# A change to a kernel

A Trainium2 kernel in raw Bass. Each change is traced through the code before it is run; then its result is given, and at the end why.

## The inputs

From the reference program:

~~~python
kernel_name = 'mk_decoder_postln_d1_seqx_r4_81aeb2'
~~~

The reference program's inputs, by name, type and shape:

~~~text
x: float32 [8, 112, 256]
ctx_1024: float32 [8, 375, 256]
mask_1x1xSxS2_ik0: int32 [1, 1, 112, 375]
L0_attn_w_qkv: float32 [256, 3072]
L0_attn_w_out: float32 [1024, 256]
L0_attn_b_out: float32 [256]
L0_xattn_Wq: float32 [256, 256]
L0_xattn_bq: float32 [256]
L0_xattn_Wk: float32 [256, 256]
L0_xattn_bk: float32 [256]
L0_xattn_Wv: float32 [256, 256]
L0_xattn_bv: float32 [256]
L0_xattn_Wo: float32 [256, 256]
L0_xattn_bo: float32 [256]
L0_ffn_up: float32 [8, 512, 256]
L0_ffn_gate: float32 [8, 512, 256]
L0_ffn_down: float32 [8, 256, 512]
L0_ffn_router: float32 [8, 256]
L0_ffn_w_up_s: float32 [512, 256]
L0_ffn_w_gate_s: float32 [512, 256]
L0_ffn_w_down_s: float32 [256, 512]
~~~

## The kernel

This version passes the check below. Parts that the changes do not touch are left out, as marked.

~~~python
from contextlib import ExitStack
import concourse.bass as bass
from concourse import mybir
dt = mybir.dt
F32, F32R, BF16, I32, U32 = dt.float32, dt.float32r, dt.bfloat16, dt.int32, dt.uint32
ALU = mybir.AluOpType
ACT = mybir.ActivationFunctionType
AX = mybir.AxisListType
B, S, C = 8, 112, 256
KC = C // 128
H = 16
D1 = 64
INNER = H * D1
G1 = 4
S2 = 375
KT = 3
SK = S2 // KT
D2 = C // H
VP = 32
E, HID = 8, 512
HT = HID // 128
T = B * S
TILE = 128
ROUTED_TILES = (T - E) // TILE + E
EPS = 1e-5
MASKED = 1e30
S2P = S2 + 1
PAIRS_H = H // 2
PARTS_K, PARTS_Q = (0, 1, 0, 1), (0, 0, 1, 1)
STACK_DMAS = len(PARTS_K) * 2
LAG = 3
PT_RING = 8
FEWEST_PAIRS = (T + 2 * TILE - 1) // (2 * TILE)
EXTRA_PAIRS = ROUTED_TILES // 2 - FEWEST_PAIRS
PAIRS = B // 2
def build(nc, a, out):
    ctx = ExitStack()
    with ctx:
        def sb(name, shape, d=F32):
            return ctx.enter_context(nc.sbuf_tensor(name, shape, d))
        def sem(name):
            return ctx.enter_context(nc.semaphore(name))
        def sems(name, n):
            return [sem(f"{name}_{j}") for j in range(n)]
        bank = [ctx.enter_context(nc.psum_tensor(f"bank{j}", [128, 512], F32)) for j in range(8)]
        slots_x = nc.dram_tensor("slots_x", (ROUTED_TILES * TILE, C), F32, kind="Internal").ap()
        slots_y = nc.dram_tensor("slots_y", (ROUTED_TILES * TILE, C), F32, kind="Internal").ap()
        k_parts = nc.dram_tensor("k_parts", (2, 2, C, S2P), F32, kind="Internal").ap()
        q_parts = nc.dram_tensor("q_parts", (2, 2, C, S), F32, kind="Internal").ap()
        ident = sb("ident", [128, 128])
# ... lines 51 to 65 left out
        UG, DN = KC * 2 * HID, HT * C
        ARENA = E * (UG + DN)
        with ExitStack() as upper:
            upper.enter_context(nc.sbuf_tensor("lower_half", [128, ARENA // 2], F32))
            kst = upper.enter_context(nc.sbuf_tensor("kst", [128, 2, PAIRS_H, S2P], F32R))
            qst = upper.enter_context(nc.sbuf_tensor("qst", [128, 2, PAIRS_H, S], F32R))
            p2_more = upper.enter_context(nc.sbuf_tensor("p2_more", [S, 4, S2], F32))
            pT2 = upper.enter_context(nc.sbuf_tensor("pT2", [128, PT_RING, KT, S], F32))
        arena = sb("arena", [128, ARENA])
        top = [0]
        def carve(n):
            top[0] += n
            assert top[0] <= ARENA // 2 or top[0] - n >= ARENA // 2 and top[0] <= ARENA
            return arena[:, top[0] - n:top[0]]
# ... lines 80 to 97 left out
        mid = sb("mid", [128, 1, 2 * KC * S2])
# ... lines 99 to 107 left out
        p2_all = sb("p2", [128, 4 * S2])
# ... lines 109 to 135 left out
        ends = sb("ends", [128, E + 1])
# ... lines 137 to 139 left out
        steps7 = sb("steps7", [128, 7])
        eidx = sb("eidx", [128, E])
        tiles_i = sb("tiles_i", [1, ROUTED_TILES])
        past = sb("past", [1, ROUTED_TILES, E - 1])
        expertf = sb("expertf", [1, ROUTED_TILES])
        expert = sb("expert", [1, ROUTED_TILES], I32)
        taken = sb("taken", [1, EXTRA_PAIRS])
        extraf = sb("extraf", [1, 1])
        extra_i = sb("extra_i", [1, 1], I32)
        xs = sb("xs", [128, 2, C])
        xsT = sb("xsT", [128, 2, KC, 128])
        lgT = mid[0:E, 0, 0:T]
        hr = mid[:, 0, 0:2 * HID].rearrange("p (b n) -> p b n", b=2)
        hrT = sb("hrT", [128, 2, HT, 128])
        gr = p2_all[:, 2 * C:2 * C + HID]
        yr = p2_all[:, 0:2 * C].rearrange("p (b n) -> p b n", b=2)
        ysh = v2_all[0:S, 0:B * C].rearrange("p (b n) -> p b n", b=B)
        ygat = xres
        mv3 = sb("mv3", [S, B, 2])
        st3 = sb("st3", [S, B, 6])
        ve3 = sb("ve3", [S, B])
        rs3 = sb("rs3", [S, B])
# ... lines 162 to 166 left out
        zeroed = sem("zeroed")
# ... lines 168 to 198 left out
        y2, st2, ag2, ve2, rstd2, x2_done, x2_kept = (sem(n) for n in ("y2", "st2", "ag2", "ve2", "rstd2", "x2_done", "x2_kept"))
        x2t_pe, x2t_sb = sem("x2t_pe"), sem("x2t_sb")
        lgt_sb = sem("lgt_sb")
        s_logit, s_route, s_incl, s_eload = sem("s_logit"), sem("s_route"), sem("s_incl"), sem("s_eload")
        sh_gu, sh_g, sh_h, sh_y, sh_ysb = (sem(n) for n in ("sh_gu", "sh_g", "sh_h", "sh_y", "sh_ysb"))
        scattered, gathered = sem("scattered"), sems("gathered", B)
        xs_loaded, ys_stored = sems("xs_loaded", 2), sems("ys_stored", 2)
        xst_pe, xst_sb, gu_pe, g_sb, h_sb, ht_pe, ht_sb, yr_pe, yr_sb = (
            sem(n) for n in ("xst_pe", "xst_sb", "gu_pe", "g_sb", "h_sb", "ht_pe", "ht_sb", "yr_pe", "yr_sb"))
        sum3, stats3, aggr3, ve3s, rstd3, done3, stored = sem("sum3"), sem("stats3"), sem("aggr3"), sem("ve3s"), sem("rstd3"), sem("done3"), sem("stored")
        PE_S1, PE_J1, PE_T1, PE_U1, PE_W1 = bank[0:2], bank[2:4], bank[4], bank[5:7], bank[7]
        PE_S2, PE_T2, PE_V2, PE_M2, PE_J2 = bank[0:3], bank[3:5], bank[5], bank[6], bank[7]
        def head1(g, n):
            return 2 * G1 * (g // 2) + 2 * n + g % 2
        def heads_done(b, h):
            return b * (H // 4) + (h // 4 + 1)
        def over_batches(eng, step):
            for p in range(2):
                step(p, p, 0, p == 0, False)
            with eng.Fori(1, PAIRS - 1) as i:
                for p in range(2):
                    step(i * 2 + p, p, i, False, False)
            for p in range(2):
                step(B - 2 + p, p, PAIRS - 1, False, p == 1)
        def late(b):
            return isinstance(b, int) and b >= B - 2
        def wait_ring(eng, h, b, first):
            if h >= PT_RING:
                eng.wait_ge(pv2, 4 * b + (h - PT_RING) // 4 + 1)
            elif not first:
                eng.wait_ge(pv2, 4 * b + (h + H - PT_RING) // 4 + 1 - 4)
        ROUTE_ONEHOT, ROUTE_SLOTS, ROUTE_EXPERTS = 4, 21, 27
        def routed_pairs(eng):
            eng.wait_ge(s_route, ROUTE_EXPERTS)
            return eng.value_load(extra_i[0:1, 0:1], min_val=0, max_val=EXTRA_PAIRS) + FEWEST_PAIRS
        block = ctx.enter_context(nc.Block())
        @block.sync
        def _(sp):
            sp.dma_start(xT[0], a["xT"][0]).then_inc(xT_loaded[0], 16)
            half = INNER // 2
            for n, start, size in (("v0", 4 * half, half), ("v1", 5 * half, half), ("q", 0, INNER), ("k", INNER, INNER)):
# ... lines 240 to 243 left out
            for j, n in enumerate(("b_out", "bv", "bo")):
                sp.dma_start(rows[:, j, :], a[n].to_broadcast([128, C])).then_inc(w_loaded["small"], 16)
            sp.dma_start(mask_i[:], a["mask"]).then_inc(w_loaded["mask"], 16)
            sp.dma_start(cols[:, 0, :], a["bq"]).then_inc(w_loaded["small"], 16)
# ... lines 248 to 255 left out
            def load_xT(b, p, i):
                sp.wait_ge(proj1[5], b - 1)
                sp.dma_start(xT[p], a["xT"][b]).then_inc(xT_loaded[p], 16)
            with sp.Fori(1, PAIRS) as i:
                for p in range(2):
                    load_xT(i * 2 + p, p, i)
            sp.wait_ge(consts, 3)
            for t in range(ROUTED_TILES):
                sp.dma_start(slots_x[t * TILE:(t + 1) * TILE, :], zeros[:]).then_inc(zeroed, 16)
            for t in range(2 * FEWEST_PAIRS, ROUTED_TILES):
                sp.dma_start(slots_y[t * TILE:(t + 1) * TILE, :], zeros[:]).then_inc(zeroed, 16)
            def load_ctx(b, p):
                sp.wait_ge(v_pe, (b - 2) * KT + KT)
                sp.dma_start(ctxT[:, p], a["ctxT"][b]).then_inc(ctx_loaded[p], 16)
            queries = (PARTS_Q, q_lo, 1, q_stored, q_parts, q_hl, qst, qst_loaded)
            keys = (PARTS_K, k_lo, KC, k_stored, k_parts, k_hl, kst, kst_loaded)
            def store_parts(which, b, p):
                _, split, per_batch, parts_stored, held, src, _, _ = which
                sp.wait_ge(split, b * per_batch + per_batch)
                sp.dma_start(held[p].rearrange("c (m x) n -> x c m n", x=128), src[:].bitcast(F32)).then_inc(parts_stored, 16)
# ... lines 276 to 291 left out
            def stage2(b, p, i, first, last):
# ... lines 293 to 296 left out
                if p == 0:
                    sp.dma_start(ug[:, bass.ds(i, 1)], a["ug"][bass.ds(i, 1)].rearrange("e p k n -> p e k n")).then_inc(w_experts, 16)
                else:
                    sp.dma_start(dn[:, bass.ds(i, 1)], a["dn"][bass.ds(i, 1)].rearrange("e p k n -> p e k n")).then_inc(w_experts, 16)
            store_parts(queries, 0, 0)
            store_parts(keys, 0, 0)
# ... lines 303 to 307 left out
            sp.wait_ge(wout1, B)
            over_batches(sp, stage2)
            sp.wait_ge(pv2, 4 * B)
            for e in range(E // 2, E):
                sp.dma_start(ug[:, e], a["ug"][e]).then_inc(w_experts, 16)
                sp.dma_start(dn[:, e], a["dn"][e]).then_inc(w_experts, 16)
            def load_tile(t, p, first):
                if not first:
                    sp.wait_ge(xst_pe, t - 1)
                sp.dma_start(xs[:, p], slots_x[bass.ds(t * TILE, TILE), :]).then_inc(xs_loaded[p], 16)
            def store_tile(t, p):
                sp.wait_ge(yr_sb, t + 1)
                sp.dma_start(slots_y[bass.ds(t * TILE, TILE), :], yr[:, p]).then_inc(ys_stored[p], 16)
            sp.wait_ge(scattered, 16 * B)
            for p in range(2):
                load_tile(p, p, True)
            pairs = routed_pairs(sp)
            with sp.Fori(0, pairs - 1) as i:
                for p in range(2):
                    load_tile(i * 2 + 2 + p, p, False)
                for p in range(2):
                    store_tile(i * 2 + p, p)
            for p in range(2):
                store_tile(pairs * 2 - 2 + p, p)
            parts = ((0, B // 2), (B // 2, B - 2), (B - 2, B))
            for start, end in parts:
                sp.wait_ge(done3, end)
                sp.dma_start(out[start:end].rearrange("b s c -> s b c"), ygat[:, start:end]).then_inc(stored, 16)
            sp.wait_ge(stored, 16 * len(parts))
        @block.gpsimd
        def _(g):
            g.memset(ident[:], 0.0).then_inc(consts, 1)
            g.memset(minus_half[:], -0.5).then_inc(consts, 1)
            g.memset(zeros[:], 0.0).then_inc(consts, 1)
# ... lines 342 to 362 left out
            def copy_x1(b, p, first):
                g.wait_ge(x1_done, b + 1)
                if not first:
                    g.wait_ge(x1t_pe, b - 1)
                    g.wait_ge(xb2, b - 1)
                g.sem_inc(pause, 1)
                g.tensor_copy(x1c[:, p], xres[:, b]).then_inc(x1c_done, 1)
# ... lines 370 to 389 left out
            def add_bo(b, p):
                g.wait_ge(x1c_done, b + 1)
                if not (isinstance(b, int) and b < 2):
                    g.wait_ge(y2, b - 1)
                g.tensor_tensor(xb[:, p], x1c[:, p], rows[0:S, 2], ALU.add).then_inc(xb2, 1)
# ... lines 395 to 403 left out
            def tail(b, p):
                g.wait_ge(ve2, b + 1)
                g.tensor_tensor(rstd[:, p:p + 1], veps[:, p:p + 1], minus_half[:], ALU.pow).then_inc(rstd2, 1)
                g.wait_ge(x2_done, b + 1)
                g.sem_inc(pause, 1)
                g.tensor_copy(xres[:, b], x2c[:, p]).then_inc(x2_kept, 1)
            add_bo(0, 0)
            copy_x1(2, 0, False)
            split_q(1, False)
            over_batches(g, stage2)
            tail(B - 1, 1)
            g.wait_ge(s_route, ROUTE_SLOTS)
            g.wait_ge(zeroed, 16 * (ROUTED_TILES + 2 * EXTRA_PAIRS))
            g.wait_ge(x2_kept, B)
            for b in range(B):
                g.indirect_dma_start(slots_x, bass.IndirectOffsetOnAxis(slot[:, b:b + 1], 0), xres[:, b], None).then_inc(scattered, 16)
            pairs = routed_pairs(g)
            for p in range(2):
                g.wait_ge(ys_stored[p], pairs * 16)
            g.sem_inc(pause, 1)
            for b in range(B):
                g.indirect_dma_start(ygat[:, b], None, slots_y, bass.IndirectOffsetOnAxis(slot[:, b:b + 1], 0)).then_inc(gathered[b], 16)
            for half in range(2):
                g.wait_ge(ve3s, half + 1)
                cut = slice(4 * half, 4 * half + 4)
                g.tensor_tensor(rs3[:, cut], ve3[:, cut], minus_half[:].to_broadcast([S, 4]), ALU.pow).then_inc(rstd3, 1)
        @block.tensor
        def _(pe):
            def project1(c, b, p, i, first):
                if c == 0:
                    pe.wait_ge(xT_loaded[p], (i + 1) * 16)
                if first and c in (0, 1, 2, 4):
                    pe.wait_ge(w_loaded[("v0", "v1", "q", None, "k")[c]], 16)
                if c >= 2:
                    pe.wait_ge(evac1[c - 2], b + 1)
                elif not first:
                    pe.wait_ge(evac1[c + 4], b)
                J = PE_J1[c % 2]
# ... lines 442 to 452 left out
            def score1(pair, b, p, first):
                pe.wait_ge(evac1[5 if pair else 4], b + 1)
                pe.wait_ge(evac1[3 if pair else 2], b + 1)
                for g in range(2):
                    if pair:
# ... lines 458 to 504 left out
            M = PE_M2
            def turn_x1(b, p, M=PE_M2):
                pe.wait_ge(x1c_done, b + 1)
                for k in range(KC):
                    mm = pe.transpose(M[:, k * S:(k + 1) * S], x1c[:, p, k * 128:(k + 1) * 128], ident[0:S, 0:S])
                mm.then_inc(x1t_pe, 1)
# ... lines 511 to 541 left out
            def first_of_stage2(c):
                J = PE_J1[c % 2]
# ... lines 544 to 624 left out
            def turn_o(b):
                pe.wait_ge(ot2, b + 1)
                for n in range(4):
                    mm = pe.transpose(M[0:S, n * 128:(n + 1) * 128], oT2[:, n, :], ident[:])
                mm.then_inc(on_pe, 1)
            def turn_on(b):
                pe.wait_ge(on_sb, b + 1)
                for k in range(KC):
                    mm = pe.transpose(M[:, k * S:(k + 1) * S], o2[:, k * 128:(k + 1) * 128], ident[0:S, 0:S])
                mm.then_inc(ont_pe, 1)
            def out2(b):
                pe.wait_ge(ont_sb, b + 1)
                for k in range(KC):
                    mm = pe.matmul(M[0:S, 0:C], on2T[:, k, :], wx[:, 3, k, :], start=(k == 0), stop=(k == KC - 1))
                mm.then_inc(wo_pe, 1)
            def turn_x2(b, p):
                pe.wait_ge(x2_done, b + 1)
                for k in range(KC):
                    mm = pe.transpose(M[:, k * S:(k + 1) * S], x2c[:, p, k * 128:(k + 1) * 128], ident[0:S, 0:S])
                mm.then_inc(x2t_pe, 1)
# ... lines 645 to 652 left out
                def turn_x1_next():
                    if isinstance(b, int) and b < 2:
                        pe.wait_ge(q_sb, b + 2)
                    else:
                        pe.wait_ge(x2t_sb, b - 1)
                    turn_x1(b + 2, p)
                def turn_o_prev():
                    if late(b):
                        pe.wait_ge(x2t_sb, b - 1)
                    else:
                        pe.wait_ge(q_sb, b + 3)
                    turn_o(b - 1)
# ... lines 665 to 690 left out
            def logits_t(b, n, bk):
                pe.wait_ge(x2t_sb, b + n)
                for k in range(KC):
                    mm = pe.matmul(bk[0:E, 0:n * S], routerT[:, k, :], x2T[:, k, b * S:(b + n) * S],
                                   start=(k == 0), stop=(k == KC - 1))
                mm.then_inc(s_logit, 1)
            def shared(n, part):
                if part == 0 and n >= 2:
                    pe.wait_ge(sh_h, n - 1)
                grp, m = n // HT, n % HT
                for k in range(KC):
                    mm = pe.matmul(bank[2 + 2 * (n % 2) + part][:, 0:4 * S], ugs[:, k, part * HID + m * 128:part * HID + (m + 1) * 128],
                                   x2T[:, k, grp * 4 * S:(grp + 1) * 4 * S], start=(k == 0), stop=(k == KC - 1))
                mm.then_inc(sh_gu, 1)
            def shared_down(grp):
                pe.wait_ge(sh_h, (grp + 1) * HT)
                for n in range(4):
                    b = grp * 4 + n
                    if b >= 2:
                        pe.wait_ge(sh_ysb, b - 1)
                    for m in range(HT):
                        mm = pe.matmul(bank[6 + b % 2][0:S, 0:C], hTs[:, m, n * S:(n + 1) * S], dns[:, m, :],
                                       start=(m == 0), stop=(m == HT - 1))
                    mm.then_inc(sh_y, 1)
# ... lines 715 to 726 left out
            for b in range(B):
                if b in (0, B - 1):
                    pe.wait_ge(lgt_sb, 2 if b == 0 else 3)
                mm = pe.transpose(bank[6][0:S, b * E:(b + 1) * E], lgT[:, b * S:(b + 1) * S], ident[0:E, 0:E])
            mm.then_inc(s_logit, 1)
# ... lines 732 to 738 left out
                shared(n, 0)
                shared(n, 1)
            shared_down(0)
            for n in (5, 6):
                shared(n, 0)
                shared(n, 1)
            pairs = routed_pairs(pe)
            XB, GB, UB, HB, YB = bank[0], bank[2:4], bank[4:6], bank[1], bank[6]
            def head_tile(t, p, i, first):
                pe.wait_ge(xs_loaded[p], (i + 1) * 16)
                if not first:
                    pe.wait_ge(xst_sb, t)
                for k in range(KC):
                    mm = pe.transpose(XB[:, k * 128:(k + 1) * 128], xs[:, p, k * 128:(k + 1) * 128], ident[:])
                mm.then_inc(xst_pe, 1)
            def gate(t, p, e, early):
                pe.wait_ge(xst_sb, t + 1)
                if not early:
                    pe.wait_ge(h_sb, t - 1)
                for k in range(KC):
                    mm = pe.matmul(GB[p][:, :], xsT[:, p, k, :], arena[:, bass.ds(e[k], HID)], start=(k == 0), stop=(k == KC - 1))
                mm.then_inc(gu_pe, 1)
            def up(t, p, e):
                for k in range(KC):
                    mm = pe.matmul(UB[p][:, :], xsT[:, p, k, :], arena[:, bass.ds(e[KC + k], HID)], start=(k == 0), stop=(k == KC - 1))
                mm.then_inc(gu_pe, 1)
            def turn_h(t, p, first):
                pe.wait_ge(h_sb, t + 1)
                if not first:
                    pe.wait_ge(ht_sb, t)
                for m in range(HT):
                    mm = pe.transpose(HB[:, m * 128:(m + 1) * 128], hr[:, p, m * 128:(m + 1) * 128], ident[:])
                mm.then_inc(ht_pe, 1)
            def down(t, p, e, first):
                pe.wait_ge(ht_sb, t + 1)
                if not first:
                    pe.wait_ge(yr_sb, t)
                else:
                    pe.wait_ge(sh_ysb, B)
                for m in range(HT):
                    mm = pe.matmul(YB[:, 0:C], hrT[:, p, m, :], arena[:, bass.ds(e[m], C)], start=(m == 0), stop=(m == HT - 1))
                mm.then_inc(yr_pe, 1)
            def of_expert(t, offsets):
                e = pe.value_load(expert[0:1, bass.ds(t, 1)], min_val=0, max_val=E - 1)
                return [pe.snap(e * (UG + DN) + o) for o in offsets]
            def gates_ups(t):
                return of_expert(t, [part * HID + k * 2 * HID for part in range(2) for k in range(KC)])
            def downs(t):
                return of_expert(t, [UG + m * C for m in range(HT)])
            last = pairs * 2 - 1
            head_tile(0, 0, 0, True)
            e = gates_ups(0)
            shared(7, 0)
            shared(7, 1)
            pe.wait_ge(w_experts, 32 * E)
            pe.wait_ge(sh_h, 7)
            gate(0, 0, e, True)
            shared_down(1)
            up(0, 0, e)
            head_tile(1, 1, 0, False)
            e, d = gates_ups(1), downs(0)
            gate(1, 1, e, True)
            turn_h(0, 0, True)
            up(1, 1, e)
            head_tile(2, 0, 1, False)
            down(0, 0, d, True)
            def step(t, p, i):
                e = gates_ups(t + 1)
                gate(t + 1, 1 - p, e, False)
                d = downs(t)
                turn_h(t, p, False)
                up(t + 1, 1 - p, e)
                if i is not None:
                    head_tile(t + 2, p, i + 1, False)
                down(t, p, d, False)
            with pe.Fori(0, pairs - 2) as i:
                step(i * 2 + 1, 1, i)
                step(i * 2 + 2, 0, i + 1)
            step(last - 2, 1, pairs - 2)
            step(last - 1, 0, None)
            d = downs(last)
            turn_h(last, 1, False)
            down(last, 1, d, False)
        @block.scalar
        def _(act):
            def evac_v(c, b, p, first):
                act.wait_ge(proj1[c], b + 1)
                if not first:
                    act.wait_ge(pv1[1], b - 1)
                act.activation(v1[p][:, 512 * c:512 * (c + 1)], PE_J1[c][0:S, :], ACT.Copy).then_inc(evac1[c], 1)
            def exps(g, b, first):
                act.wait_ge(max1, b * 4 + (g + 1))
# ... lines 831 to 836 left out
                e.then_inc(exp1[g], 1)
            def evac_o(half, b, p, early):
                act.wait_ge(pv1[half], b + 1)
                if half == 0 and not early:
                    act.wait_ge(wout1, b - 1)
                act.activation(oT1[p][:, 4 * half:4 * half + 4, :],
                               PE_U1[half][:, 0:4 * S].rearrange("p (k n) -> p k n", k=4), ACT.Copy).then_inc(ot1[half], 1)
            def evac_k(m, b, first, J=PE_J2):
                act.wait_ge(k_pe, b * KC + (m + 1))
                if m == 0 and not first:
                    act.wait_ge(k_stored, b * 16)
                act.activation(k_hl[:, 0, m, 0:S2], J[:, 0:S2], ACT.Identity, bias=cols[:, 1, m:m + 1]).then_inc(k_hi, 1)
            def turn_evac(kind, b, p, M=PE_M2):
                if kind == "x1":
                    act.wait_ge(x1t_pe, b + 1)
                    act.activation(x1T[:], M[:, 0:KC * S].rearrange("p (k n) -> p k n", k=KC), ACT.Copy).then_inc(x1t_sb, 1)
                if kind == "on":
                    act.wait_ge(ont_pe, b + 1)
                    act.activation(on2T[:], M[:, 0:KC * S].rearrange("p (k n) -> p k n", k=KC), ACT.Copy).then_inc(ont_sb, 1)
                if kind == "x2":
                    act.wait_ge(x2t_pe, b + 1)
                    act.activation(x2T[:, :, bass.ds(b * S, S)], M[:, 0:KC * S].rearrange("p (k n) -> p k n", k=KC),
                                   ACT.Copy).then_inc(x2t_sb, 1)
            for c in range(2):
                evac_v(c, 0, 0, True)
# ... lines 862 to 879 left out
            def exps2(h, b):
                act.wait_ge(max2[h % 4], heads_done(b, h))
                act.activation(p2[h % 8], p2[h % 8], ACT.Exp, bias=nm2[:, h:h + 1], scale=-1.0).then_inc(exp2[h % 4], 1)
            def evac_pt(h, b, first):
                act.wait_ge(turn2[h % 4], heads_done(b, h))
                wait_ring(act, h, b, first)
                act.activation(pT2[0:SK, h % PT_RING], PE_T2[h % 2][0:SK, 0:KT * S].rearrange("p (k n) -> p k n", k=KT),
                               ACT.Copy).then_inc(pt2[h % 4], 1)
            turn_evac("x1", 1, 1)
            for m in range(KC):
# ... lines 890 to 911 left out
            def evac_logits(n, b0, b1, bk):
                act.wait_ge(s_logit, n)
                act.activation(lgT[:, b0 * S:b1 * S], bk[0:E, 0:(b1 - b0) * S], ACT.Copy).then_inc(lgt_sb, 1)
            def shared_silu(n):
                act.wait_ge(sh_gu, 2 * n + 1)
                if n >= 1:
                    act.wait_ge(sh_h, n)
                act.activation(gs[:], bank[2 + 2 * (n % 2)][:, 0:4 * S], ACT.Silu).then_inc(sh_g, 1)
            evac_logits(1, 0, 4, bank[0])
            turn_evac("on", B - 1, 1)
            evac_logits(2, 4, B - 1, bank[1])
            shared_silu(0)
            turn_evac("x2", B - 1, 1)
            for n in range(1, 2 * HT):
                shared_silu(n)
            def tile_ahead(t, p):
                act.wait_ge(gu_pe, t * 2 + 3)
                act.wait_ge(h_sb, t + 1)
                act.activation(gr[:], bank[2 + 1 - p][:], ACT.Silu).then_inc(g_sb, 1)
                act.wait_ge(ht_pe, t + 1)
                act.activation(hrT[:, p], bank[1][:].rearrange("p (k n) -> p k n", k=HT), ACT.Copy).then_inc(ht_sb, 1)
            pairs = routed_pairs(act)
            act.wait_ge(gu_pe, 1)
            act.wait_ge(sh_h, 2 * HT)
            act.activation(gr[:], bank[2][:], ACT.Silu).then_inc(g_sb, 1)
            tile_ahead(0, 0)
            with act.Fori(0, pairs - 1) as i:
                tile_ahead(i * 2 + 1, 1)
                tile_ahead(i * 2 + 2, 0)
            act.wait_ge(ht_pe, pairs * 2)
            act.activation(hrT[:, 1], bank[1][:].rearrange("p (k n) -> p k n", k=HT), ACT.Copy).then_inc(ht_sb, 1)
        @block.vector
        def _(v):
            def evac_qk(c, b, p, first):
                v.wait_ge(proj1[c], b + 1)
                if not first:
                    v.wait_ge(scores1[3], b - 1)
                dst = (qT if c < 4 else kT)[p][:, 4 * (c % 2):4 * (c % 2) + 4, :]
                v.tensor_scalar(dst, PE_J1[c % 2][:, 0:4 * S].rearrange("p (k n) -> p k n", k=4),
                                D1 ** -0.5 if c < 4 else 1.0, None, ALU.mult).then_inc(evac1[c], 1)
            def rowmax(g, b, first):
                v.wait_ge(scores1[g], b + 1)
                if not first:
                    v.wait_ge(exp1[g], b)
                v.tensor_reduce(nm1[:, G1 * g:G1 * g + G1], PE_S1[g % 2][0:S, 0:G1 * S].rearrange("p (k n) -> p k n", k=G1),
                                AX.X, ALU.max, negate=True).then_inc(max1, 1)
            def normalise(g, b):
                c = slice(G1 * g, G1 * g + G1)
                v.wait_ge(exp1[g], b + 1)
                v.reciprocal(rc1[:, c], rs1[:, c]).then_inc(rcp1, 1)
                v.wait_ge(rcp1, b * 4 + (g + 1))
                v.tensor_tensor(p1[g], p1[g], rc1[:, c].unsqueeze(2).to_broadcast([S, G1, S]), ALU.mult).then_inc(norm1, 1)
            def evac_pt(g, b, first):
                v.wait_ge(turn1, b * 4 + (g + 1))
                if not first:
                    v.wait_ge(pv1[g // 2], b)
                v.tensor_copy(pT1[g], PE_T1[0:S, 0:G1 * S].rearrange("p (k n) -> p k n", k=G1)).then_inc(pt1, 1)
            def layernorm_a(src, done, added, b, p, sy, ss, sa, sv):
# ... lines 970 to 977 left out
                v.wait_ge(sa, b + 1)
                v.tensor_scalar(veps[:, p:p + 1], mv[:, p, 1:2], EPS, None, ALU.add).then_inc(sv, 1)
            def ln1_a(b, p):
                layernorm_a(PE_W1[0:S, 0:C], wout1, xb1, b, p, y1, st1, ag1, ve1)
            def ln1_b(b, p):
                v.wait_ge(rstd1, b + 1)
                v.tensor_scalar(xres[:, b], ybuf[:, p], mv[:, p, 0:1], rstd[:, p:p + 1], ALU.subtract, ALU.mult).then_inc(x1_done, 1)
            def mask_bias():
                v.wait_ge(w_loaded["mask"], 16)
                v.tensor_scalar(mask0[:], mask_i[:], 0.0, None, ALU.is_equal).then_inc(prep, 1)
                v.wait_ge(prep, 1)
                v.tensor_reduce(allm[:], mask0[:], AX.X, ALU.min).then_inc(prep, 1)
                v.wait_ge(prep, 2)
                v.tensor_scalar(anym[:], allm[:], -1.0, 1.0, ALU.mult, ALU.add).then_inc(prep, 1)
                v.wait_ge(prep, 3)
                v.wait_ge(consts, 6)
                v.tensor_scalar(anyw[:], ones[:], anym[:], None, ALU.mult).then_inc(prep, 1)
                v.tensor_scalar(bias[:], mask0[:], anym[:], MASKED, ALU.mult, ALU.mult).then_inc(prep, 1)
            def query_scale():
                v.wait_ge(q_any, 1)
                v.tensor_scalar(qscale[:], PE_W1[:, 0:S], -D2 ** -0.5, None, ALU.mult).then_inc(prep, 1)
# ... lines 999 to 1006 left out
            def split_k(m, b, J=PE_J2):
                v.wait_ge(k_hi, b * KC + (m + 1))
                v.scalar_tensor_tensor(out=k_hl[:, 1, m, 0:S2], in0=J[:, 0:S2], scalar=cols[:, 1, m:m + 1],
                                       in1=k_hl[:, 0, m, 0:S2].bitcast(F32), op0=ALU.add, op1=ALU.subtract).then_inc(k_lo, 1)
            def evac_v(t, b, p, first, J=PE_J2):
                v.wait_ge(v_pe, b * KT + (t + 1))
                if not first and t == 0:
                    v.wait_ge(pv2, 4 * b - 4)
                v.tensor_tensor(v2[:, p, t, :, 0:D2], J[0:SK, 0:C].rearrange("p (h d) -> p h d", h=H),
                                rows[0:SK, 1, :].rearrange("p (h d) -> p h d", h=H), ALU.add).then_inc(v_sb, 1)
# ... lines 1017 to 1072 left out
            def evac_pt2(h, b, first):
                v.wait_ge(turn2[h % 4], heads_done(b, h))
                wait_ring(v, h, b, first)
                v.tensor_copy(pT2[0:SK, h % PT_RING], PE_T2[h % 2][0:SK, 0:KT * S].rearrange("p (k n) -> p k n", k=KT)).then_inc(pt2[h % 4], 1)
            def evac_ot(b, first):
                v.wait_ge(pv2, 4 * b + 4)
                if not first:
                    v.wait_ge(on_pe, b)
                v.tensor_copy(oT2[:], PE_V2[:, 0:4 * S].rearrange("p (k n) -> p k n", k=4)).then_inc(ot2, 1)
# ... lines 1082 to 1088 left out
            def ln2_a(b, p):
                layernorm_a(PE_M2[0:S, 0:C], wo_pe, xb2, b, p, y2, st2, ag2, ve2)
            def ln2_b(b, p, early):
                v.wait_ge(rstd2, b + 1)
                if not early:
                    v.wait_ge(x2t_pe, b - 1)
                    v.wait_ge(x2_kept, b - 1)
                v.tensor_scalar(x2c[:, p], ybuf[:, p], mv[:, p, 0:1], rstd[:, p:p + 1], ALU.subtract, ALU.mult).then_inc(x2_done, 1)
# ... lines 1097 to 1129 left out
            def shared_product(k):
                v.wait_ge(sh_g, k + 1)
                v.wait_ge(sh_gu, 2 * k + 2)
                v.tensor_tensor(hTs[:, k % HT, :], gs[:], bank[3 + 2 * (k % 2)][:, 0:4 * S], ALU.mult).then_inc(sh_h, 1)
            n = [0]
            def chain(ins):
                n[0] += 1
                ins.then_inc(s_route, 1)
                v.wait_ge(s_route, n[0])
            v.wait_ge(s_logit, 3)
            v.tensor_copy(lgT[:, (B - 1) * S:B * S], bank[7][0:E, 0:S]).then_inc(lgt_sb, 1)
            shared_product(0)
            v.wait_ge(s_logit, 4)
# ... lines 1143 to 1164 left out
            for e in range(E):
                if e == 0:
                    v.tensor_copy(ends[:, 1:2], ntile[:, 0:1]).then_inc(s_eload, 1)
                else:
                    v.wait_ge(s_eload, e)
                    v.tensor_tensor(ends[:, e + 1:e + 2], ends[:, e:e + 1], ntile[:, e:e + 1], ALU.add).then_inc(s_eload, 1)
            v.wait_ge(s_eload, E)
            shared_product(3)
# ... lines 1173 to 1177 left out
            chain(v.tensor_scalar(slot[:], slotf[:], -1.0, None, ALU.add))
            assert n[0] == ROUTE_SLOTS
            chain(v.tensor_tensor(past[:], tiles_i[:].unsqueeze(2).to_broadcast([1, ROUTED_TILES, E - 1]),
                                  ends[0:1, 1:E].unsqueeze(1).to_broadcast([1, ROUTED_TILES, E - 1]), ALU.is_ge))
            chain(v.tensor_reduce(expertf[:], past[:], AX.X, ALU.add))
            chain(v.tensor_copy(expert[:], expertf[:]))
            chain(v.tensor_tensor(taken[:], tiles_i[:].rearrange("a (n two) -> a n two", two=2)[:, FEWEST_PAIRS:, 0],
                                  ends[0:1, E:E + 1].to_broadcast([1, EXTRA_PAIRS]), ALU.is_lt))
            chain(v.tensor_reduce(extraf[:], taken[:], AX.X, ALU.add))
            chain(v.tensor_copy(extra_i[:], extraf[:]))
            assert n[0] == ROUTE_EXPERTS
            def shared_sum(b):
                v.wait_ge(sh_y, b + 1)
                v.tensor_tensor(ysh[:, b], bank[6 + b % 2][0:S, 0:C], xres[:, b], ALU.add).then_inc(sh_ysb, 1)
            v.wait_ge(x2_kept, B)
            for b in range(4):
                shared_sum(b)
            for k in range(4, 7):
                if k == 4:
                    v.wait_ge(sh_y, 4)
                shared_product(k)
            def evac_x(t, p, early):
                v.wait_ge(xst_pe, t + 1)
                if not early:
                    v.wait_ge(gu_pe, t * 2 - 2)
                v.tensor_copy(xsT[:, p], bank[0][:, 0:KC * 128].rearrange("p (k n) -> p k n", k=KC)).then_inc(xst_sb, 1)
            def product(t, p, early):
                v.wait_ge(g_sb, t + 1)
                v.wait_ge(gu_pe, t * 2 + 2)
                if not early:
                    v.wait_ge(ht_pe, t - 1)
                v.tensor_tensor(hr[:, p], gr[:], bank[4 + p][:], ALU.mult).then_inc(h_sb, 1)
            def evac_y(t, p, i, early):
                v.wait_ge(yr_pe, t + 1)
                if not early:
                    v.wait_ge(ys_stored[p], i * 16)
                v.tensor_copy(yr[:, p], bank[6][:, 0:C]).then_inc(yr_sb, 1)
            evac_x(0, 0, True)
            shared_product(7)
            for b in range(4, B):
                shared_sum(b)
            product(0, 0, True)
            evac_x(1, 1, True)
            product(1, 1, True)
            evac_x(2, 0, False)
            evac_y(0, 0, 0, True)
            product(2, 0, False)
            evac_x(3, 1, False)
            evac_y(1, 1, 0, True)
            pairs = routed_pairs(v)
            with v.Fori(1, pairs - 1) as i:
                for p in range(2):
                    product(i * 2 + 1 + p, 1 - p, False)
                    evac_x(i * 2 + 2 + p, p, False)
                    evac_y(i * 2 + p, p, i, False)
            product(pairs * 2 - 1, 1, False)
            evac_y(pairs * 2 - 2, 0, pairs - 1, False)
            evac_y(pairs * 2 - 1, 1, pairs - 1, False)
            def final(b):
                v.tensor_scalar(ygat[:, b], ysh[:, b], mv3[:, b, 0:1], rs3[:, b:b + 1], ALU.subtract, ALU.mult).then_inc(done3, 1)
            for n in range(B + 2):
                if n < B:
                    v.wait_ge(gathered[n], 16)
                    v.tensor_tensor(ysh[:, n], ysh[:, n], ygat[:, n], ALU.add).then_inc(sum3, 1)
# ... lines 1242 to 1247 left out
                if n in (5, 9):
                    half = (n - 5) // 4
                    v.wait_ge(aggr3, 4 * half + 4)
                    v.tensor_scalar(ve3[:, 4 * half:4 * half + 4], mv3[:, 4 * half:4 * half + 4, 1], EPS, None, ALU.add).then_inc(ve3s, 1)
            for b in range(B):
                if b % 4 == 0:
                    v.wait_ge(rstd3, b // 4 + 1)
                final(b)
def kernel(**inputs):
# ... lines 1257 to 1259 left out
    g = {k: np.asarray(v) for k, v in inputs.items()}
    def tiles(w):
        return np.ascontiguousarray(w.reshape(-1, 128, w.shape[1]).transpose(1, 0, 2))
    def per_batch(x):
        return np.ascontiguousarray(x.transpose(0, 2, 1).reshape(B, KC, 128, -1).transpose(0, 2, 1, 3))
    gates = list(g["L0_ffn_gate"]) + [g["L0_ffn_w_gate_s"]]
    ups = list(g["L0_ffn_up"]) + [g["L0_ffn_w_up_s"]]
    downs = list(g["L0_ffn_down"]) + [g["L0_ffn_w_down_s"]]
# ... lines 1268 to 1288 left out
    aps = {n: nc.dram_tensor("in_" + n, v.shape, dt.from_np(v.dtype), kind="ExternalInput").ap() for n, v in arrays.items()}
    out = nc.dram_tensor("out_x", (B, S, C), F32, kind="ExternalOutput").ap()
# ... lines 1291 to 1294 left out
~~~

## The check

Each version is built for the chip and then run in the instruction-level simulator with its race detector on. The run must end, and the outputs must be finite and agree with the reference within bounds. A version can fail by a data race, a semaphore race, a deadlock, NaN or inf, wrong values, a read of memory that it has not written, or a refusal by the build. The simulator fills memory that was never written with NaN and refuses most reads of bytes that still belong to an earlier tile.

## Change 1, to the kernel above

~~~diff
--- before.py
+++ after.py
@@ -30,8 +30,8 @@
 STACK_DMAS = len(PARTS_K) * 2
 LAG = 3
 PT_RING = 8
-FEWEST_PAIRS = (T + 2 * TILE - 1) // (2 * TILE)
-EXTRA_PAIRS = ROUTED_TILES // 2 - FEWEST_PAIRS
+FEWEST_TILES = -(-T // TILE)
+EXTRA_TILES = ROUTED_TILES - FEWEST_TILES
 PAIRS = B // 2
 def build(nc, a, out):
     ctx = ExitStack()
@@ -143,16 +143,16 @@
         past = sb("past", [1, ROUTED_TILES, E - 1])
         expertf = sb("expertf", [1, ROUTED_TILES])
         expert = sb("expert", [1, ROUTED_TILES], I32)
-        taken = sb("taken", [1, EXTRA_PAIRS])
+        taken = sb("taken", [1, EXTRA_TILES])
         extraf = sb("extraf", [1, 1])
         extra_i = sb("extra_i", [1, 1], I32)
-        xs = sb("xs", [128, 2, C])
-        xsT = sb("xsT", [128, 2, KC, 128])
+        xs = sb("xs", [128, C])
+        xsT = sb("xsT", [128, KC, 128])
         lgT = mid[0:E, 0, 0:T]
-        hr = mid[:, 0, 0:2 * HID].rearrange("p (b n) -> p b n", b=2)
-        hrT = sb("hrT", [128, 2, HT, 128])
+        hr = mid[:, 0, 0:HID]
+        hrT = sb("hrT", [128, HT, 128])
         gr = p2_all[:, 2 * C:2 * C + HID]
-        yr = p2_all[:, 0:2 * C].rearrange("p (b n) -> p b n", b=2)
+        yr = p2_all[:, 0:C]
         ysh = v2_all[0:S, 0:B * C].rearrange("p (b n) -> p b n", b=B)
         ygat = xres
         mv3 = sb("mv3", [S, B, 2])
@@ -202,7 +202,7 @@
         s_logit, s_route, s_incl, s_eload = sem("s_logit"), sem("s_route"), sem("s_incl"), sem("s_eload")
         sh_gu, sh_g, sh_h, sh_y, sh_ysb = (sem(n) for n in ("sh_gu", "sh_g", "sh_h", "sh_y", "sh_ysb"))
         scattered, gathered = sem("scattered"), sems("gathered", B)
-        xs_loaded, ys_stored = sems("xs_loaded", 2), sems("ys_stored", 2)
+        xs_loaded, ys_stored = sem("xs_loaded"), sem("ys_stored")
         xst_pe, xst_sb, gu_pe, g_sb, h_sb, ht_pe, ht_sb, yr_pe, yr_sb = (
             sem(n) for n in ("xst_pe", "xst_sb", "gu_pe", "g_sb", "h_sb", "ht_pe", "ht_sb", "yr_pe", "yr_sb"))
         sum3, stats3, aggr3, ve3s, rstd3, done3, stored = sem("sum3"), sem("stats3"), sem("aggr3"), sem("ve3s"), sem("rstd3"), sem("done3"), sem("stored")
@@ -228,9 +228,9 @@
             elif not first:
                 eng.wait_ge(pv2, 4 * b + (h + H - PT_RING) // 4 + 1 - 4)
         ROUTE_ONEHOT, ROUTE_SLOTS, ROUTE_EXPERTS = 4, 21, 27
-        def routed_pairs(eng):
+        def routed_tiles(eng):
             eng.wait_ge(s_route, ROUTE_EXPERTS)
-            return eng.value_load(extra_i[0:1, 0:1], min_val=0, max_val=EXTRA_PAIRS) + FEWEST_PAIRS
+            return eng.value_load(extra_i[0:1, 0:1], min_val=0, max_val=EXTRA_TILES) + FEWEST_TILES
         block = ctx.enter_context(nc.Block())
         @block.sync
         def _(sp):
@@ -262,7 +262,7 @@
             sp.wait_ge(consts, 3)
             for t in range(ROUTED_TILES):
                 sp.dma_start(slots_x[t * TILE:(t + 1) * TILE, :], zeros[:]).then_inc(zeroed, 16)
-            for t in range(2 * FEWEST_PAIRS, ROUTED_TILES):
+            for t in range(FEWEST_TILES, ROUTED_TILES):
                 sp.dma_start(slots_y[t * TILE:(t + 1) * TILE, :], zeros[:]).then_inc(zeroed, 16)
             def load_ctx(b, p):
                 sp.wait_ge(v_pe, (b - 2) * KT + KT)
@@ -311,24 +311,19 @@
             for e in range(E // 2, E):
                 sp.dma_start(ug[:, e], a["ug"][e]).then_inc(w_experts, 16)
                 sp.dma_start(dn[:, e], a["dn"][e]).then_inc(w_experts, 16)
-            def load_tile(t, p, first):
-                if not first:
-                    sp.wait_ge(xst_pe, t - 1)
-                sp.dma_start(xs[:, p], slots_x[bass.ds(t * TILE, TILE), :]).then_inc(xs_loaded[p], 16)
-            def store_tile(t, p):
+            def load_tile(t):
+                sp.dma_start(xs[:], slots_x[bass.ds(t * TILE, TILE), :]).then_inc(xs_loaded, 16)
+            def store_tile(t):
                 sp.wait_ge(yr_sb, t + 1)
-                sp.dma_start(slots_y[bass.ds(t * TILE, TILE), :], yr[:, p]).then_inc(ys_stored[p], 16)
+                sp.dma_start(slots_y[bass.ds(t * TILE, TILE), :], yr).then_inc(ys_stored, 16)
             sp.wait_ge(scattered, 16 * B)
-            for p in range(2):
-                load_tile(p, p, True)
-            pairs = routed_pairs(sp)
-            with sp.Fori(0, pairs - 1) as i:
-                for p in range(2):
-                    load_tile(i * 2 + 2 + p, p, False)
-                for p in range(2):
-                    store_tile(i * 2 + p, p)
-            for p in range(2):
-                store_tile(pairs * 2 - 2 + p, p)
+            load_tile(0)
+            tiles = routed_tiles(sp)
+            with sp.Fori(0, tiles - 1) as t:
+                sp.wait_ge(xst_pe, t + 1)
+                load_tile(t + 1)
+                store_tile(t)
+            store_tile(tiles - 1)
             parts = ((0, B // 2), (B // 2, B - 2), (B - 2, B))
             for start, end in parts:
                 sp.wait_ge(done3, end)
@@ -413,13 +408,11 @@
             over_batches(g, stage2)
             tail(B - 1, 1)
             g.wait_ge(s_route, ROUTE_SLOTS)
-            g.wait_ge(zeroed, 16 * (ROUTED_TILES + 2 * EXTRA_PAIRS))
+            g.wait_ge(zeroed, 16 * (ROUTED_TILES + EXTRA_TILES))
             g.wait_ge(x2_kept, B)
             for b in range(B):
                 g.indirect_dma_start(slots_x, bass.IndirectOffsetOnAxis(slot[:, b:b + 1], 0), xres[:, b], None).then_inc(scattered, 16)
-            pairs = routed_pairs(g)
-            for p in range(2):
-                g.wait_ge(ys_stored[p], pairs * 16)
+            g.wait_ge(ys_stored, routed_tiles(g) * 16)
             g.sem_inc(pause, 1)
             for b in range(B):
                 g.indirect_dma_start(ygat[:, b], None, slots_y, bass.IndirectOffsetOnAxis(slot[:, b:b + 1], 0)).then_inc(gathered[b], 16)
@@ -742,41 +735,41 @@
             for n in (5, 6):
                 shared(n, 0)
                 shared(n, 1)
-            pairs = routed_pairs(pe)
-            XB, GB, UB, HB, YB = bank[0], bank[2:4], bank[4:6], bank[1], bank[6]
-            def head_tile(t, p, i, first):
-                pe.wait_ge(xs_loaded[p], (i + 1) * 16)
+            tiles = routed_tiles(pe)
+            XB, GB, UB, HB, YB = bank[0], bank[2], bank[4], bank[1], bank[6]
+            def head_tile(t, first):
+                pe.wait_ge(xs_loaded, t * 16 + 16)
                 if not first:
                     pe.wait_ge(xst_sb, t)
                 for k in range(KC):
-                    mm = pe.transpose(XB[:, k * 128:(k + 1) * 128], xs[:, p, k * 128:(k + 1) * 128], ident[:])
+                    mm = pe.transpose(XB[:, k * 128:(k + 1) * 128], xs[:, k * 128:(k + 1) * 128], ident[:])
                 mm.then_inc(xst_pe, 1)
-            def gate(t, p, e, early):
+            def gate(t, e, first):
                 pe.wait_ge(xst_sb, t + 1)
-                if not early:
-                    pe.wait_ge(h_sb, t - 1)
+                if not first:
+                    pe.wait_ge(g_sb, t)
                 for k in range(KC):
-                    mm = pe.matmul(GB[p][:, :], xsT[:, p, k, :], arena[:, bass.ds(e[k], HID)], start=(k == 0), stop=(k == KC - 1))
+                    mm = pe.matmul(GB[:, :], xsT[:, k, :], arena[:, bass.ds(e[k], HID)], start=(k == 0), stop=(k == KC - 1))
                 mm.then_inc(gu_pe, 1)
-            def up(t, p, e):
+            def up(t, e):
                 for k in range(KC):
-                    mm = pe.matmul(UB[p][:, :], xsT[:, p, k, :], arena[:, bass.ds(e[KC + k], HID)], start=(k == 0), stop=(k == KC - 1))
+                    mm = pe.matmul(UB[:, :], xsT[:, k, :], arena[:, bass.ds(e[KC + k], HID)], start=(k == 0), stop=(k == KC - 1))
                 mm.then_inc(gu_pe, 1)
-            def turn_h(t, p, first):
+            def turn_h(t, first):
                 pe.wait_ge(h_sb, t + 1)
                 if not first:
                     pe.wait_ge(ht_sb, t)
                 for m in range(HT):
-                    mm = pe.transpose(HB[:, m * 128:(m + 1) * 128], hr[:, p, m * 128:(m + 1) * 128], ident[:])
+                    mm = pe.transpose(HB[:, m * 128:(m + 1) * 128], hr[:, m * 128:(m + 1) * 128], ident[:])
                 mm.then_inc(ht_pe, 1)
-            def down(t, p, e, first):
+            def down(t, e, first):
                 pe.wait_ge(ht_sb, t + 1)
-                if not first:
+                if first:
+                    pe.wait_ge(sh_ysb, B)
+                else:
                     pe.wait_ge(yr_sb, t)
-                else:
-                    pe.wait_ge(sh_ysb, B)
                 for m in range(HT):
-                    mm = pe.matmul(YB[:, 0:C], hrT[:, p, m, :], arena[:, bass.ds(e[m], C)], start=(m == 0), stop=(m == HT - 1))
+                    mm = pe.matmul(YB[:, 0:C], hrT[:, m, :], arena[:, bass.ds(e[m], C)], start=(m == 0), stop=(m == HT - 1))
                 mm.then_inc(yr_pe, 1)
             def of_expert(t, offsets):
                 e = pe.value_load(expert[0:1, bass.ds(t, 1)], min_val=0, max_val=E - 1)
@@ -785,40 +778,32 @@
                 return of_expert(t, [part * HID + k * 2 * HID for part in range(2) for k in range(KC)])
             def downs(t):
                 return of_expert(t, [UG + m * C for m in range(HT)])
-            last = pairs * 2 - 1
-            head_tile(0, 0, 0, True)
+            head_tile(0, True)
             e = gates_ups(0)
             shared(7, 0)
             shared(7, 1)
             pe.wait_ge(w_experts, 32 * E)
             pe.wait_ge(sh_h, 7)
-            gate(0, 0, e, True)
+            gate(0, e, True)
             shared_down(1)
-            up(0, 0, e)
-            head_tile(1, 1, 0, False)
-            e, d = gates_ups(1), downs(0)
-            gate(1, 1, e, True)
-            turn_h(0, 0, True)
-            up(1, 1, e)
-            head_tile(2, 0, 1, False)
-            down(0, 0, d, True)
-            def step(t, p, i):
+            up(0, e)
+            head_tile(1, False)
+            def step(t, first, last):
                 e = gates_ups(t + 1)
-                gate(t + 1, 1 - p, e, False)
+                gate(t + 1, e, False)
                 d = downs(t)
-                turn_h(t, p, False)
-                up(t + 1, 1 - p, e)
-                if i is not None:
-                    head_tile(t + 2, p, i + 1, False)
-                down(t, p, d, False)
-            with pe.Fori(0, pairs - 2) as i:
-                step(i * 2 + 1, 1, i)
-                step(i * 2 + 2, 0, i + 1)
-            step(last - 2, 1, pairs - 2)
-            step(last - 1, 0, None)
-            d = downs(last)
-            turn_h(last, 1, False)
-            down(last, 1, d, False)
+                turn_h(t, first)
+                up(t + 1, e)
+                if not last:
+                    head_tile(t + 2, False)
+                down(t, d, first)
+            step(0, True, False)
+            with pe.Fori(1, tiles - 2) as t:
+                step(t, False, False)
+            step(tiles - 2, False, True)
+            d = downs(tiles - 1)
+            turn_h(tiles - 1, False)
+            down(tiles - 1, d, False)
         @block.scalar
         def _(act):
             def evac_v(c, b, p, first):
@@ -924,22 +909,24 @@
             turn_evac("x2", B - 1, 1)
             for n in range(1, 2 * HT):
                 shared_silu(n)
-            def tile_ahead(t, p):
-                act.wait_ge(gu_pe, t * 2 + 3)
-                act.wait_ge(h_sb, t + 1)
-                act.activation(gr[:], bank[2 + 1 - p][:], ACT.Silu).then_inc(g_sb, 1)
+            def tile_silu(t, first):
+                act.wait_ge(gu_pe, t * 2 + 1)
+                if not first:
+                    act.wait_ge(h_sb, t)
+                act.activation(gr[:], bank[2][:], ACT.Silu).then_inc(g_sb, 1)
+            def evac_h(t, first):
                 act.wait_ge(ht_pe, t + 1)
-                act.activation(hrT[:, p], bank[1][:].rearrange("p (k n) -> p k n", k=HT), ACT.Copy).then_inc(ht_sb, 1)
-            pairs = routed_pairs(act)
-            act.wait_ge(gu_pe, 1)
-            act.wait_ge(sh_h, 2 * HT)
-            act.activation(gr[:], bank[2][:], ACT.Silu).then_inc(g_sb, 1)
-            tile_ahead(0, 0)
-            with act.Fori(0, pairs - 1) as i:
-                tile_ahead(i * 2 + 1, 1)
-                tile_ahead(i * 2 + 2, 0)
-            act.wait_ge(ht_pe, pairs * 2)
-            act.activation(hrT[:, 1], bank[1][:].rearrange("p (k n) -> p k n", k=HT), ACT.Copy).then_inc(ht_sb, 1)
+                if not first:
+                    act.wait_ge(yr_pe, t)
+                act.activation(hrT[:], bank[1][:].rearrange("p (k n) -> p k n", k=HT), ACT.Copy).then_inc(ht_sb, 1)
+            tiles = routed_tiles(act)
+            tile_silu(0, True)
+            tile_silu(1, False)
+            evac_h(0, True)
+            with act.Fori(1, tiles - 1) as t:
+                tile_silu(t + 1, False)
+                evac_h(t, False)
+            evac_h(tiles - 1, False)
         @block.vector
         def _(v):
             def evac_qk(c, b, p, first):
@@ -1181,8 +1168,7 @@
                                   ends[0:1, 1:E].unsqueeze(1).to_broadcast([1, ROUTED_TILES, E - 1]), ALU.is_ge))
             chain(v.tensor_reduce(expertf[:], past[:], AX.X, ALU.add))
             chain(v.tensor_copy(expert[:], expertf[:]))
-            chain(v.tensor_tensor(taken[:], tiles_i[:].rearrange("a (n two) -> a n two", two=2)[:, FEWEST_PAIRS:, 0],
-                                  ends[0:1, E:E + 1].to_broadcast([1, EXTRA_PAIRS]), ALU.is_lt))
+            chain(v.tensor_tensor(taken[:], tiles_i[:, FEWEST_TILES:], ends[0:1, E:E + 1].to_broadcast([1, EXTRA_TILES]), ALU.is_lt))
             chain(v.tensor_reduce(extraf[:], taken[:], AX.X, ALU.add))
             chain(v.tensor_copy(extra_i[:], extraf[:]))
             assert n[0] == ROUTE_EXPERTS
@@ -1196,43 +1182,39 @@
                 if k == 4:
                     v.wait_ge(sh_y, 4)
                 shared_product(k)
-            def evac_x(t, p, early):
+            def evac_x(t, first):
                 v.wait_ge(xst_pe, t + 1)
-                if not early:
-                    v.wait_ge(gu_pe, t * 2 - 2)
-                v.tensor_copy(xsT[:, p], bank[0][:, 0:KC * 128].rearrange("p (k n) -> p k n", k=KC)).then_inc(xst_sb, 1)
-            def product(t, p, early):
+                if not first:
+                    v.wait_ge(gu_pe, t * 2)
+                v.tensor_copy(xsT[:], bank[0][:, 0:KC * 128].rearrange("p (k n) -> p k n", k=KC)).then_inc(xst_sb, 1)
+            def product(t, first):
                 v.wait_ge(g_sb, t + 1)
                 v.wait_ge(gu_pe, t * 2 + 2)
-                if not early:
-                    v.wait_ge(ht_pe, t - 1)
-                v.tensor_tensor(hr[:, p], gr[:], bank[4 + p][:], ALU.mult).then_inc(h_sb, 1)
-            def evac_y(t, p, i, early):
+                if not first:
+                    v.wait_ge(ht_pe, t)
+                v.tensor_tensor(hr[:], gr[:], bank[4][:], ALU.mult).then_inc(h_sb, 1)
+            def evac_y(t, first):
                 v.wait_ge(yr_pe, t + 1)
-                if not early:
-                    v.wait_ge(ys_stored[p], i * 16)
-                v.tensor_copy(yr[:, p], bank[6][:, 0:C]).then_inc(yr_sb, 1)
-            evac_x(0, 0, True)
+                if not first:
+                    v.wait_ge(ys_stored, t * 16)
+                v.tensor_copy(yr[:], bank[6][:, 0:C]).then_inc(yr_sb, 1)
+            evac_x(0, True)
             shared_product(7)
             for b in range(4, B):
                 shared_sum(b)
-            product(0, 0, True)
-            evac_x(1, 1, True)
-            product(1, 1, True)
-            evac_x(2, 0, False)
-            evac_y(0, 0, 0, True)
-            product(2, 0, False)
-            evac_x(3, 1, False)
-            evac_y(1, 1, 0, True)
-            pairs = routed_pairs(v)
-            with v.Fori(1, pairs - 1) as i:
-                for p in range(2):
-                    product(i * 2 + 1 + p, 1 - p, False)
-                    evac_x(i * 2 + 2 + p, p, False)
-                    evac_y(i * 2 + p, p, i, False)
-            product(pairs * 2 - 1, 1, False)
-            evac_y(pairs * 2 - 2, 0, pairs - 1, False)
-            evac_y(pairs * 2 - 1, 1, pairs - 1, False)
+            product(0, True)
+            evac_x(1, False)
+            product(1, False)
+            evac_x(2, False)
+            evac_y(0, True)
+            tiles = routed_tiles(v)
+            with v.Fori(1, tiles - 2) as t:
+                product(t + 1, False)
+                evac_x(t + 2, False)
+                evac_y(t, False)
+            product(tiles - 1, False)
+            evac_y(tiles - 2, False)
+            evac_y(tiles - 1, False)
             def final(b):
                 v.tensor_scalar(ygat[:, b], ysh[:, b], mv3[:, b, 0:1], rs3[:, b:b + 1], ALU.subtract, ALU.mult).then_inc(done3, 1)
             for n in range(B + 2):
~~~

### Trace

1. Hunks in the diff's order:
- Constants: `FEWEST_PAIRS`/`EXTRA_PAIRS` become `FEWEST_TILES`/`EXTRA_TILES`.
- Buffers: `taken` is resized; `xs`, `xsT`, `hr`, `hrT` and `yr` go from two halves to one.
- Semaphores: `xs_loaded` and `ys_stored` go from two each to one each.
- `routed_pairs` becomes `routed_tiles`.
- SP: the zeroing of `slots_y` has a new range; the load/store loop is per tile.
- GpSimd: new `zeroed` count; one `ys_stored` wait.
- PE: gate only in bank 2, up only in bank 4; `head_tile`, `gate`, `up`, `turn_h`, `down`, `step` and the loop are per tile.
- ACT: `tile_silu` and `evac_h` replace `tile_ahead`; the wait on `sh_h` of 2*HT goes.
- DVE: `taken` formula; `evac_x`, `product`, `evac_y` and their order per tile.

2. Constants. T = 896, so `FEWEST_TILES` = 7. `ROUTED_TILES` = 888//128 + 8 = 14, so `EXTRA_TILES` = 7. `tiles_i[:, FEWEST_TILES:]` has 7 entries, matching `taken` [1, 7] and the broadcast. If `ends[E]` is N, the count of indices 7..13 below N is N-7, so `tiles` = N, between 7 and 14. The chain still has six links after `ROUTE_SLOTS` (21 to 27), so the assert on 27 holds.

3. Zeroing. SP issues 14 DMAs to `slots_x` and 7 to `slots_y`, 21 in all. GpSimd waits for 16 * (14 + 7) = 336 = 21 * 16. Tile stores to `slots_y` come after `scattered`, which comes after that wait. The counts agree.

4. Shapes and names. `xs` is [128, 256], `xsT` [128, 2, 128], `hrT` [128, 4, 128]; `hr` and `yr` are access patterns of 512 and 256 columns. Each indexing on PE, ACT and DVE matches these. `yr` passed bare to the DMA is already a slice. Space only shrinks. No operand moves to an engine that cannot reach it; GpSimd gets no PSUM operand.

5. Could the single `xs_loaded` and `ys_stored` mix increments of two DMAs? The Trainium skill's DMA page warns that two DMAs in flight on one semaphore can meet a wait before the first has landed. Load t+1 follows `sp.wait_ge(xst_pe, t + 1)`, and PE reached that count only after `pe.wait_ge(xs_loaded, t * 16 + 16)`. Only one load is in flight. Store t follows `yr_sb` t+1, which follows `v.wait_ge(ys_stored, t * 16)`. Only one store is in flight either.

6. PSUM takeover from the shared expert. `shared(6, …)` used banks 2 and 3, `shared(7, …)` banks 4 and 5. `gate(0, e, True)` writes bank 2 after `pe.wait_ge(sh_h, 7)`, so the sixth-index product, and hence its silu, is finished. `up(0, e)` writes bank 4 after `shared_down(1)`, which waits `sh_h` 8. Bank 4 is free.

7. The removed ACT wait on `sh_h` 8: may `tile_silu(0, True)` write `gr` while `shared_product(7)` still reads `gs`? `gr` is `p2_all[:, 512:1024]`. The definition of `gs` lies in left-out lines, so an overlap can neither be shown nor excluded. PSUM is apart: silu reads bank 2 while the product reads bank 5.

8. Single buffers in the first tiles. `gate(1)` waits `g_sb` 1, so bank 2 has been read. `turn_h(0)` waits `h_sb` 1, so `up(1)` may overwrite bank 4. `tile_silu(1)` waits `h_sb` 1 before rewriting `gr`. `product(1)` waits `ht_pe` 1 before rewriting `hr`. `evac_x(1)` waits `gu_pe` 2, so gate 0 and up 0 have read `xsT`. `evac_h(1)` waits `yr_pe` 1 before rewriting `hrT`. These have closing waits.

9. Does every wait get its increment? SP by hand:
- `load_tile(0)`; after `routed_tiles`, trip t=0: wait `xst_pe` 1, `load_tile(1)`, then `store_tile(0)`, which does `sp.wait_ge(yr_sb, 1)`.
- Trip t=1: wait `xst_pe` 2, `load_tile(2)`, then `store_tile(1)`.
So load 2 is issued only once `yr_sb` is 1.

10. PE by hand: `head_tile(0)` (`xs_loaded` 16, `xst_pe` 1), gate 0, up 0 (`gu_pe` 2), `head_tile(1)` (`xs_loaded` 32, `xst_sb` 1; `xst_pe` 2). Then `step(0, True, False)`: gate 1 needs `xst_sb` 2 and `g_sb` 1, turn_h 0 needs `h_sb` 1, up 1 brings `gu_pe` to 4. Next `if not last: head_tile(t + 2, False)` runs `head_tile(2)`: `pe.wait_ge(xs_loaded, 48)`. Only after it comes `down(0, d, True)`, the sole source of `yr_pe` 1.

11. Is there another route to `yr_sb` 1? Its increment is on `evac_y`, whose first call is `evac_y(0, True)` with `v.wait_ge(yr_pe, 1)`. That is the output of `down(0)`, which sits behind `head_tile(2)` in PE's program. The cycle: PE waits for `xs_loaded` 48; it holds 32. SP, which alone issues load 2, waits for `yr_sb` 1; it holds 0. DVE cannot raise it before `yr_pe` 1. PE raises that only after its wait.

12. DVE blocks as well: after `product(1)` it meets `evac_x(2)`, waiting `xst_pe` 3 from the same `head_tile(2)`, before `evac_y(0)`. The kernel before the change issued loads 0 and 1, then loads 2 and 3, and only then stores 0 and 1, so tile 2 was on its way before any store. That lead is gone, while `head_tile(t + 2)` before `down(t)` remains.

13. The data do not matter: `tiles` is at least 7, so `step(0)` always has `last` False and trip t=1 always exists.

14. Weighing: the cycle among SP, PE and DVE is certain on every schedule at tile 0 of the routed experts. The only open earlier suspicion is the unseen place of `gs` in step 7, which printed lines do not support. A hang is the forecast.

Verdict before the run: it deadlocks (chance of passing: 2 in 100).

### Result

The version deadlocked.

~~~text
DeadlockException: Deadlock detected!
simulate(): machine quiescent with 5 timeline(s) still parked — deadlock:
  Core 0: SP waits for DVE, DVE waits for PE, PE waits for SP.
  The program has branches, so an instruction said to be still to come may never run.
  Core 0: SP is stuck at I-5771 (FusedRegOps, just before kernel.py:318): yr_sb (Sem242) is 0 and must be >= 1. DVE I-5609 (TensorCopy, kernel.py:1200) would add 1, but comes 2 instructions after I-5606, where DVE is stuck; 3 more instructions would add to it.
  Core 0: DVE is stuck at I-5606 (EventSemaphore, just before kernel.py:1189): xst_pe (Sem234) is 2 and must be >= 3. PE I-3124 (Matmult, kernel.py:745) would add 1, but comes 2 instructions after I-3122, where PE is stuck; 1 more instruction would add to it.
  Core 0: PE is stuck at I-3122 (EventSemaphore, just before kernel.py:745): xs_loaded (Sem232) is 32 and must be >= 48. SP I-386 (DMACopy, kernel.py:315) adds 16 on each pass of its loop, and SP is stuck in that loop at I-5771.
  Core 0: ACT is stuck at I-4270 (EventSemaphore, just before kernel.py:916): gu_pe (Sem236) is 4 and must be >= 5. PE I-3194 (Matmult, kernel.py:752) would add 1, but comes 23 instructions after I-3122, where PE is stuck; 3 more instructions would add to it.
  Core 0: PL is stuck at I-686 (EventSemaphore, just before kernel.py:418): ys_stored (Sem233) is 0 and must be >= 144. SP I-394 (DMACopy, kernel.py:318) would add 16, but comes 1 instruction after I-5771, where SP is stuck; 1 more instruction would add to it.
~~~

## Trying a fix

Steps 9 to 12 found this cycle: SP waits for `yr_sb` 1, DVE for `xst_pe` 3, PE for `xs_loaded` 48. The loop body `load_tile(t + 1)` before `store_tile(t)` starts it. SP must issue load t+2 before store t; reordering PE alone would leave DVE's `evac_x(2)` blocked.

~~~diff
--- before.py
+++ after.py
@@ -319,9 +319,12 @@
             sp.wait_ge(scattered, 16 * B)
             load_tile(0)
+            sp.wait_ge(xst_pe, 1)
+            load_tile(1)
             tiles = routed_tiles(sp)
-            with sp.Fori(0, tiles - 1) as t:
-                sp.wait_ge(xst_pe, t + 1)
-                load_tile(t + 1)
+            with sp.Fori(0, tiles - 2) as t:
+                sp.wait_ge(xst_pe, t + 2)
+                load_tile(t + 2)
                 store_tile(t)
+            store_tile(tiles - 2)
             store_tile(tiles - 1)
             parts = ((0, B // 2), (B // 2, B - 2), (B - 2, B))
~~~

Load t+2 now needs only `xst_pe` t+2, raised by `head_tile(t + 1)`, so the single `xs` is free and PE reaches `down(t)`. The loop ends with load `tiles - 1`, and two stores follow, so every count is met. The stores before a load need only an earlier `down`. The open risk is the dropped ACT wait on `sh_h`, should `gs` and `gr` overlap; the run reported no race there before the hang. A pass is likely. Chance of passing: 84 in 100.

The patched version passed the check.

The run confirms that the cycle is gone with only SP's order changed; the patched version was not run on a chip. It cures the fault and keeps the single buffers, giving up no part of the change. "Load t+2 now needs only `xst_pe` t+2" is false: for t of at least 1 it also stands behind `store_tile(t - 1)`, which waits for `yr_sb` t. "SP must issue load t+2 before store t" holds only while PE and DVE keep their orders; the reason given after it rules out moving PE alone, not moving both. The forecast's doubt about `gs` rests on left-out lines.

## Why change 1 failed

The waits of a queue are met in program order, so a cycle of waits across queues never opens, whatever the timing. This comes from the code. With PE's order kept, SP must therefore have issued each load that PE wants before its `down(t, …)` ahead of the store that waits for that `down`. Before the change SP's loop issued loads 2 and 3 ahead of `store_tile(0, 0)`. The patch issues load 2 ahead of `store_tile(0)` with one `xs`, so the fault lies in SP's order and not in the single buffer. A chip would hang too; the Trainium skill's hang page gives unsatisfiable semaphore waits as a cause (not run).

The trace in hindsight. Steps 9 to 12 decided it and hold. Step 2's `tiles` as N between 7 and 14 fits the message: Pool's 144 is 9 * 16.

Step 4's remark that space only shrinks is false: `taken` grows from 3 entries (`EXTRA_PAIRS`) to 7 (`EXTRA_TILES`). The total still shrinks, and the slip does not bear on the hang.

Step 7 rested on left-out lines for the place of `gs`. The patched version leaves ACT's order and the missing `sh_h` wait as they are and passed, so the check found no race there; nothing was shown on a chip.

To carry over. When one queue both loads tiles and stores results, compare the loads that its consumers wait for before they finish tile t with the loads that the queue issues before its wait to store tile t. The second must include all of the first, whatever the number of buffers.
